# A change to a kernel

A Trainium2 kernel in Tile for eight cores. Each change is traced through the code before it is run; then its result is given, and at the end why.

## The inputs

From the reference program:

~~~python
kernel_name = 'mk_xattn_ffn_d1_seqx_r4_75c39f'
~~~

The reference program's inputs, by name, type and shape, before any split over the cores:

~~~text
x: bfloat16 [8, 256, 512]
ctx_2048: bfloat16 [8, 256, 512]
L0_xattn_theta_w: bfloat16 [128, 256]
L0_xattn_theta_b: bfloat16 [128]
L0_xattn_phi_w: bfloat16 [128, 256]
L0_xattn_phi_b: bfloat16 [128]
L0_xattn_g_w: bfloat16 [128, 256]
L0_xattn_g_b: bfloat16 [128]
L0_xattn_ln_gamma: bfloat16 [128, 512]
L0_xattn_ln_beta: bfloat16 [128, 512]
L0_xattn_out_w: bfloat16 [256, 128]
L0_xattn_out_b: bfloat16 [256]
L0_ffn_gate_w: bfloat16 [32, 512]
L0_ffn_w_gate: bfloat16 [32, 512, 192]
L0_ffn_w_up: bfloat16 [32, 512, 192]
L0_ffn_w_down: bfloat16 [32, 192, 512]
~~~

## The kernel

This version passes the check below.

~~~python
import numpy as np
import concourse.bass as bass
import concourse.tile as tile
from concourse import mybir
from concourse.libnrt import PhysicalAddress, get_dma_mask_from_physical, logical_to_physical_core_id
from concourse.dve_ops import TENSOR_TENSOR_REDUCE
BF = mybir.dt.bfloat16
F16 = mybir.dt.float16
F32 = mybir.dt.float32
I32 = mybir.dt.int32
ACT = mybir.ActivationFunctionType
ALU = mybir.AluOpType
AX = mybir.AxisListType
PE = mybir.EngineType.PE
ACTE = mybir.EngineType.Activation
DVE = mybir.EngineType.DVE
POOL = mybir.EngineType.Pool
SP = mybir.EngineType.SP
CORES = ("core_a", "core_b", "hbm")
NE = 32
NS = 2048
WIN = 256
EPS = 1e-5
PARTS = ((0, 0, 256), (0, 256, 256), (1, 0, 256), (1, 256, 256))
GROUPS = (((1, 4), (4, 8)), ((1, 4), (4, 8)), ((1, 4), (4, 8)), ((1, 3), (3, 5), (5, 8)))
YW = NS + 2 * WIN
def input_shard_spec():
    return {"x": (CORES, None, None), "ctx_2048": (CORES, None, None)}
def kernel(tc, ins, outs):
    nc = tc.nc
    out = outs[0]
    x_d, c_d = ins["x"], ins["ctx_2048"]
    wg_d, wu_d, wd_d = ins["L0_ffn_w_gate"], ins["L0_ffn_w_up"], ins["L0_ffn_w_down"]
    before = (np.arange(32)[:, None] < np.arange(32)[None, :]).astype(np.float16)
    tri32 = np.concatenate([np.tile(before, (1, 3)), np.eye(32, 96, 1) * (np.arange(96) < 32)], 1).astype(np.float16)
    quarter = np.where((np.arange(96) < 32) | (np.arange(96) == 64), 1.0, 0.25)[:, None]
    small = np.concatenate([np.broadcast_to(-512.0 * np.arange(4, dtype=np.float32), (96, 4)), quarter], 1)
    c_tri32 = nc.inline_tensor(tri32, name="c_tri32")
    c_slot = nc.inline_tensor(np.arange(1, NS + 1, dtype=np.float16)[None, :].copy(), name="c_slot")
    c_small = nc.inline_tensor(np.ascontiguousarray(small, dtype=np.float32), name="c_small")
    import contextlib
    with contextlib.ExitStack() as es:
        const = es.enter_context(tc.sbuf_pool(name="const", bufs=1))
        wpool = es.enter_context(tc.sbuf_pool(name="wts", bufs=12))
        wcp = es.enter_context(tc.sbuf_pool(name="wcp", bufs=3))
        front = es.enter_context(contextlib.ExitStack())
        early = front.enter_context(tc.sbuf_pool(name="early", bufs=1))
        def ct(shape, dt, name):
            return const.tile(shape, dt, name=name)
        x_sb = early.tile([128, 2, 512], BF, name="x_sb")
        c_sb = early.tile([128, 2, 512], BF, name="c_sb")
        wraw = early.tile([128, 3, 256], BF, name="wraw")
        tri_sb = ct([128, 640], F16, "tri_sb")
        id16 = tri_sb[:, 0:128]
        tri = [tri_sb[:, 128 + 256 * t:384 + 256 * t] for t in range(2)]
        owraw = early.tile([128, 2, 128], BF, name="owraw")
        gwraw = early.tile([32, 512], BF, name="gwraw")
        bias_bf = ct([128, 5], BF, "bias_bf")
        gam = early.tile([128, 512], BF, name="gam")
        bet = early.tile([128, 512], BF, name="bet")
        tri32_sb = ct([32, 192], F16, "tri32_sb")
        io512 = ct([128, 512], F16, "io512")
        io256 = io512[:, 1:1 + WIN]
        slot_sb = ct([1, NS], F16, "slot_sb")
        small_sb = ct([96, 5], F32, "small_sb")
        warm = ct([128, 1], F32, "warm")
        eye_sb = ct([128, 384], BF, "eye_sb")
        idb = eye_sb[:, 128:256]
        wide = [eye_sb[:, 128:384], eye_sb[:, 0:256]]
        nc.sync.dma_start(out=x_sb[:, 0, :], in_=x_d[0, 0:128, :])
        nc.scalar.dma_start(out=x_sb[:, 1, :], in_=x_d[0, 128:256, :])
        wsrc = [ins[f"L0_xattn_{nm}_w"] for nm in ("phi", "theta", "g")]
        nc.scalar.dma_start(out=wraw[:, 1, :], in_=wsrc[1][:, :])
        nc.sync.dma_start(out=wraw[:, 0, :], in_=wsrc[0][:, :])
        nc.sync.dma_start(out=c_sb[:], in_=c_d[0].rearrange("(t p) f -> p t f", p=128))
        nc.sync.dma_start(out=wraw[:, 2, :], in_=wsrc[2][:, :])
        nc.gpsimd.memset(eye_sb[:], 0.0)
        nc.gpsimd.affine_select(out=idb, in_=idb, pattern=[[-1, 128]], compare_op=ALU.not_equal, fill=1.0, base=0,
                                channel_multiplier=1)
        for i, nm in enumerate(("theta_b", "phi_b", "g_b")):
            nc.gpsimd.dma_start(out=bias_bf[:, i:i + 1], in_=ins[f"L0_xattn_{nm}"].rearrange("(p o) -> p o", o=1))
        nc.gpsimd.tensor_copy(out=id16, in_=idb)
        nc.vector.memset(warm[:], 0.0)
        zero = early.tile([128, 512], BF, name="zero")
        nc.vector.memset(zero[:], 0.0)
        nc.scalar.activation(out=warm[:], in_=warm[:], func=ACT.Exp)
        ones16 = ct([128, 1], F16, "ones16")
        nc.vector.memset(ones16[:], 1.0)
        mhalf = ct([128, 2], F32, "mhalf")
        nc.vector.memset(mhalf[:], -0.5)
        onesf = ct([128, 128], F32, "onesf")
        nc.vector.memset(onesf[:], 1.0 / 128.0)
        bias = ct([128, 5], F32, "bias")
        two = ct([128, 1], F32, "two")
        nc.vector.memset(two[:], -2.0)
        gbe = ct([128, 2], F32, "gbe")
        gb2 = ct([128, 2], F32, "gb2")
        mones = ct([128, 128], F32, "mones")
        nc.vector.memset(mones[:], -1.0 / 128.0)
        wgrp = []
        for g in range(NE // 2):
            e0 = 2 * g
            wg = wpool.tile([128, 2, 768], BF, name="wg")
            wu = wpool.tile([128, 2, 768], BF, name="wu")
            wd1 = wpool.tile([128, 2, 512], BF, name="wd1")
            wd2 = wpool.tile([128, 512], BF, name="wd2")
            step = 2 if g < NE // 2 - 4 else 1
            for j in range(0, 2, step):
                js, ej = slice(j, j + step), slice(e0 + j, e0 + j + step)
                nc.sync.dma_start(out=wg[:, js], in_=wg_d[ej].rearrange("e (p k) i -> p e (k i)", k=4))
                nc.sync.dma_start(out=wu[:, js], in_=wu_d[ej].rearrange("e (p k) i -> p e (k i)", k=4))
                nc.sync.dma_start(out=wd1[:, js], in_=wd_d[ej, 0:128, :].rearrange("e i h -> i e h"))
                for i in range(j, j + step):
                    nc.sync.dma_start(out=wd2[64 * i:64 * i + 64, :], in_=wd_d[e0 + i, 128:192, :])
            wgrp.append((wg, wu, wd1, wd2))
            if g == 0:
                nc.sync.dma_start(out=owraw[:], in_=ins["L0_xattn_out_w"].rearrange("(p t) l -> p t l", t=2))
                nc.sync.dma_start(out=gwraw[:], in_=ins["L0_ffn_gate_w"][:, :])
                nc.sync.dma_start(out=gam[:], in_=ins["L0_xattn_ln_gamma"][:, :])
            elif g == 1:
                nc.sync.dma_start(out=bet[:], in_=ins["L0_xattn_ln_beta"][:, :])
                for t in range(2):
                    nc.sync.dma_start(out=bias_bf[:, 3 + t:4 + t],
                                      in_=ins["L0_xattn_out_b"][t * 128:(t + 1) * 128].rearrange("(p o) -> p o", o=1))
            elif g == 2:
                nc.sync.dma_start(out=tri32_sb[:], in_=c_tri32[:, :])
                nc.sync.dma_start(out=small_sb[:], in_=c_small[:, :])
                nc.sync.dma_start(out=slot_sb[:], in_=c_slot[:, :])
        x2 = ct([128, 2, 512], F32, "x2")
        xn2 = ct([128, 2, 4, 128], F16, "xn2")
        M32 = ct([128, 2, 32], F16, "M32")
        Z96 = ct([128, 2, 96], F16, "Z96")
        w16 = ct([128, 2, 33], F16, "w16")
        wdf = ct([128, 2, 32], F32, "wdf")
        G96 = ct([96, 256], F16, "G96")
        E96 = ct([96, NS], F16, "E96")
        m8 = ct([128, 2, 8], F32, "m8")
        rep = ct([128, 2, NE], F32, "rep")
        zl = ct([128, 2, NE], F32, "zl")
        ex = ct([128, 2, NE], F32, "ex")
        ssum = ct([128, 2, 2], F32, "ssum")
        offc = ct([96, 4], F32, "offc")
        nf = ct([96, 2], F32, "nf")
        n16 = ct([32, 1], F16, "n16")
        tbl = [ct([1, 32], I32, "tbl0"), ct([1, 64], I32, "tbl1")]
        tbn, tbo = [tbl[1][:].rearrange("o (q k i) -> o k q i", k=2, i=4)[:, k] for k in range(2)]
        pos = ct([128, 2, NE], F32, "pos")
        def consts(eng, vals):
            rs = {}
            for v in vals:
                r = eng.alloc_register(f"c{v}_{eng.engine}".replace(".", "_"))
                eng.reg_mov(r, v)
                rs[v] = r
            return rs
        c_pe = consts(nc.tensor, (1,))
        c_ac = consts(nc.scalar, (0, 1, 2, WIN, YW))
        c_dv = consts(nc.vector, (0, 1, 2, WIN, YW))
        wcs = {}
        h2buf = [[const.tile([128, WIN], BF, name=f"h2_{j}_{b}") for b in range(2)] for j in range(2)]
        def third(g):
            wg, wu, _, _ = wgrp[g]
            wc = wcp.tile([128, 8, 128], BF, name="wc")
            step = 2 if g < NE // 2 - 4 else 1
            for j in range(0, 2, step):
                for i, w in enumerate((wg, wu)):
                    nc.gpsimd.tensor_copy(out=wc[:, 4 * j:4 * j + 4 * step, 64 * i:64 * i + 64],
                                          in_=w[:, j:j + step].rearrange("p e (k i) -> p (e k) i", k=4)[:, :, 128:192])
            wcs[g] = wc
        xpe = {}
        def loadm(i, a, engine, lo, hi, cnt=4):
            _, vals = nc.values_load_multi_w_load_instructions(
                tbl[i][0:1, a:a + cnt], engines=[engine], min_val=lo, max_val=hi,
                skip_runtime_bounds_check_because="counts of a one-hot mask over 256 tokens, 8 per token")
            return vals
        def shapes_pe(e0, cnt):
            one = (c_pe[1], c_pe[1])
            n = loadm(0, e0, PE, 1, WIN, cnt)
            for i in range(0, cnt, 4):
                rg = [nc.tensor.shape_register(e0 + i + v) for v in range(4)]
                nc.tensor.move_shape(rg, [[(c_pe[1], v), one, one, one] for v in n[i:i + 4]])
                for v in range(4):
                    xpe[e0 + i + v] = rg[v]
        with tc.sbuf_pool(name="att", bufs=1) as att, tc.psum_pool(name="aps", bufs=3) as aps, \
                tc.psum_pool(name="apt", bufs=1) as apt, tc.psum_pool(name="ap1", bufs=1) as ap1, \
                tc.sbuf_pool(name="awk", bufs=4) as awk, \
                tc.manual_schedule(engines={PE, ACTE, DVE, POOL}):
            def at(shape, dt, name):
                return att.tile(shape, dt, name=name)
            st, mv = at([128, 2, 6], F32, "st"), at([128, 2, 2], F32, "mv")
            rs = [at([128, 1], F32, f"rs{t}") for t in range(2)]
            rs2 = ct([128, 2], F32, "rs2")
            wT = [at([128, 2, 128], BF, f"wT{i}") for i in range(3)]
            xn = [at([128, 512], F16, f"xn{t}") for t in range(2)]
            th, ph = at([128, 512], F16, "th"), at([128, 512], F16, "ph")
            g_sb = at([128, 4, 128], F16, "g_sb")
            PT = [at([128, 4, 128], F16, f"PT{t}") for t in range(4)]
            stx = at([128, 4, 6], F32, "stx")
            owT, gwT = at([128, 256], F16, "owT"), at([128, 4, 32], F16, "gwT")
            gsum, gwc = at([32, 1], F32, "gsum"), at([32, 512], F16, "gwc")
            px = [ap1.tile([128, 512], F32, name=f"px{t}") for t in range(2)]
            pstx = [ap1.tile([128, 2, 128], F32, name=f"pstx{a}") for a in range(2)]
            def bank(name, shape=(128, 512), dt=F32):
                return aps.tile(list(shape), dt, name=name, tag="ps")
            def rstd(t, src):
                nc.vector.bn_stats(out=st[:, t, :], in_=src)
                nc.vector.bn_aggr(out=mv[:, t, :], in_=st[:, t, :])
                nc.vector.tensor_scalar(out=rs[t][:], in0=mv[:, t, 1:2], scalar1=EPS, scalar2=None, op0=ALU.add)
                nc.gpsimd.tensor_tensor(out=rs[t][:], in0=rs[t][:], in1=mhalf[:, 0:1], op=ALU.pow)
            def turn_w(i):
                pt = bank("ptw", (128, 2, 128), BF)
                for k in range(2):
                    nc.tensor.transpose(pt[:, k, :], wraw[:, i, k * 128:(k + 1) * 128], idb)
                nc.scalar.activation(out=wT[i][:], in_=pt[:], func=ACT.Copy)
            def busy(n, w=512):
                for _ in range(n):
                    nc.tensor.matmul(px[1][:, 0:w], lhsT=zero[:, 0:128], rhs=zero[:, 0:w], start=True, stop=True)
            busy(6)
            turn_w(1)
            turn_w(0)
            busy(1)
            rstd(0, x_sb[:, 0, :])
            rstd(1, x_sb[:, 1, :])
            nc.gpsimd.tensor_copy(out=bias[:, 0:3], in_=bias_bf[:, 0:3])
            for i, f in enumerate((1.0, 2.0)):
                nc.gpsimd.tensor_scalar(out=gbe[:, i:i + 1], in0=bias_bf[:, 2:3], scalar1=f, scalar2=None, op0=ALU.mult)
            nc.gpsimd.tensor_copy(out=gb2[:, 0:1], in_=gbe[:, 0:1])
            nc.gpsimd.tensor_tensor(out=gb2[:, 1:2], in0=gbe[:, 0:1], in1=gbe[:, 0:1], op=ALU.mult)
            nc.gpsimd.tensor_scalar(out=gb2[:, 1:2], in0=gb2[:, 1:2], scalar1=EPS, scalar2=None, op0=ALU.add)
            for t in range(2):
                nc.vector.tensor_scalar(out=xn[t][:], in0=x_sb[:, t, :], scalar1=mv[:, t, 0:1], scalar2=rs[t][:],
                                        op0=ALU.subtract, op1=ALU.mult)
            ps = bank("ps")
            for k in range(2):
                nc.tensor.matmul(ps[:], lhsT=wT[1][:, k, :], rhs=c_sb[:, k, :], start=(k == 0), stop=(k == 1))
            nc.scalar.activation(out=th[:], in_=ps[:], func=ACT.Identity, bias=bias[:, 0:1])
            for c in range(2):
                cs = slice(256 * c, 256 * c + 256)
                ps = bank("ps", (128, 256))
                for k in range(2):
                    nc.tensor.matmul(ps[:], lhsT=wT[0][:, k, :], rhs=xn[k][:, cs], start=(k == 0), stop=(k == 1))
                if c:
                    nc.scalar.activation(out=ph[:, cs], in_=ps[:], func=ACT.Identity, bias=bias[:, 1:2])
                else:
                    nc.vector.tensor_scalar(out=ph[:, cs], in0=ps[:], scalar1=bias[:, 1:2], scalar2=None, op0=ALU.add)
            turn_w(2)
            psg = apt.tile([128, 512], F32, name="psg", tag="ptr")
            def gx():
                for s in range(4):
                    for k in range(2):
                        nc.tensor.matmul(psg[:, s * 128:(s + 1) * 128], lhsT=xn[k][:, s * 128:(s + 1) * 128],
                                         rhs=wT[2][:, k, :], start=(k == 0), stop=(k == 1))
            S, P, nms, sms, dia = {}, {}, {}, {}, {}
            def score(t):
                S[t] = bank("ps")
                nc.tensor.matmul(S[t][:], lhsT=th[:, t * 128:(t + 1) * 128], rhs=ph[:], start=True, stop=True)
            def rowmax(t):
                nms[t] = awk.tile([128, 1], F32, name="nm")
                nc.vector.tensor_reduce(out=nms[t][:], in_=S[t][:], axis=AX.X, op=ALU.max, negate=True)
            def expo(t):
                sms[t] = awk.tile([128, 1], F32, name="sm")
                P[t] = awk.tile([128, 512], F16, name="P")
                nc.scalar.activation(out=P[t][:], in_=S[t][:], func=ACT.Exp, bias=nms[t][:], accum_out=sms[t][:])
            def normal(t):
                nc.vector.reciprocal(out=sms[t][:], in_=sms[t][:])
                dia[t] = awk.tile([128, 128], F16, name="dia")
                nc.vector.tensor_scalar(out=dia[t][:], in0=id16, scalar1=sms[t][:], scalar2=None, op0=ALU.mult)
            pts = {}
            def flip(t):
                pts[t] = bank("ptp", (128, 4, 128)) if t else apt.tile([128, 4, 128], F32, name="ptp0", tag="ptr")
                for s in range(4):
                    nc.tensor.matmul(pts[t][:, s, :], lhsT=P[t][:, s * 128:(s + 1) * 128], rhs=dia[t][:],
                                     start=True, stop=True)
            def flipped(t):
                if t == 1:
                    nc.vector.tensor_copy(out=PT[t][:], in_=pts[t][:])
                else:
                    nc.scalar.activation(out=PT[t][:], in_=pts[t][:], func=ACT.Copy)
            def mix(t):
                dst = pstx[t % 2][:, t // 2, :]
                for s in range(4):
                    nc.tensor.matmul(dst, lhsT=g_sb[:, s, :], rhs=PT[t][:, s, :], start=(s == 0), stop=(s == 3))
            def mixstat(t):
                nc.vector.bn_stats(out=stx[:, t, :], in_=pstx[t % 2][:, t // 2, :])
            def resid(t):
                for k, src in enumerate((x_sb, c_sb)):
                    nc.tensor.matmul(px[t][:], lhsT=idb, rhs=src[:, t, :], start=(k == 0), stop=False)
            score(0)
            score(1)
            gx()
            rowmax(0)
            rowmax(1)
            expo(0)
            nc.scalar.activation(out=g_sb[:].rearrange("p a b -> p (a b)"), in_=psg[:], func=ACT.Copy)
            expo(1)
            score(2)
            rowmax(2)
            busy(2)
            score(3)
            expo(2)
            normal(0)
            rowmax(3)
            third(0)
            for j in range(2):
                for b in range(2):
                    nc.gpsimd.memset(h2buf[j][b][:], 0.0)
            nc.gpsimd.memset(tri_sb[:, 128:640], 1.0)
            for t in range(2):
                nc.gpsimd.affine_select(out=tri[t], in_=tri[t], pattern=[[1, 256]], compare_op=ALU.is_gt, fill=0.0,
                                        base=-128 * t, channel_multiplier=-1)
            nc.gpsimd.iota(io512[:], pattern=[[1, 512]], base=0, channel_multiplier=0,
                           allow_small_or_imprecise_dtypes=True)
            busy(1)
            flip(0)
            flipped(0)
            expo(3)
            normal(1)
            flip(1)
            normal(2)
            flipped(1)
            flip(2)
            flipped(2)
            mix(0)
            mixstat(0)
            normal(3)
            busy(1)
            mix(1)
            psm = apt.tile([128, 2], F32, name="psm", tag="ptr")
            nc.tensor.matmul(psm[:], lhsT=onesf[:], rhs=gb2[:], start=True, stop=False)
            flip(3)
            mixstat(1)
            flipped(3)
            busy(1)
            mix(2)
            mixstat(2)
            nc.scalar.activation(out=gwc[:], in_=gwraw[:], func=ACT.Copy, scale=-1.0 / 512, accum_out=gsum[:])
            nc.scalar.activation(out=gwc[:], in_=gwraw[:], func=ACT.Identity, bias=gsum[:])
            pt = bank("ptr2", (128, 256), BF)
            for t in range(2):
                nc.tensor.transpose(pt[:, t * 128:(t + 1) * 128], owraw[:, t, :], idb)
            nc.scalar.activation(out=owT[:].rearrange("l (p t) -> l t p", t=2),
                                 in_=pt[:].rearrange("l (t p) -> l t p", t=2), func=ACT.Copy)
            mix(3)
            mixstat(3)
            nc.scalar.activation(out=warm[:], in_=sms[3][:], func=ACT.Silu)
            pT = {}
            def residT(k):
                pT[k] = bank("pT", (128, 256)) if k < 3 else apt.tile([128, 256], F32, name="pT3", tag="ptr")
                for i in range(4):
                    nc.tensor.matmul(pT[k][:], lhsT=(x_sb, c_sb)[i // 2][:, i % 2, k * 128:(k + 1) * 128],
                                     rhs=wide[i % 2], start=(i == 0), stop=False)
            residT(0)
            resid(0)
            mw = at([128, 3], F32, "mw")
            nc.vector.bn_aggr(out=mw[:, 0:2], in_=stx[:].rearrange("p a b -> p (a b)"))
            nc.vector.scalar_tensor_tensor(out=mw[:, 2:3], in0=mw[:, 0:1], scalar=gbe[:, 1:2], in1=mw[:, 0:1],
                                           op0=ALU.add, op1=ALU.mult)
            nc.tensor.matmul(psm[:], lhsT=onesf[:], rhs=mw[:, 0:2], start=False, stop=False)
            nc.tensor.matmul(psm[:, 1:2], lhsT=onesf[:], rhs=mw[:, 2:3], start=False, stop=True)
            residT(1)
            residT(2)
            mq, nmu = at([128, 2], F32, "mq"), at([128, 1], F32, "nmu")
            nv, mg = at([128, 1], F32, "nv"), at([128, 1], F32, "mg")
            nc.vector.tensor_copy(out=mq[:], in_=psm[:])
            nc.vector.tensor_scalar(out=nmu[:], in0=psm[:, 0:1], scalar1=-1.0, scalar2=None, op0=ALU.mult)
            nc.vector.tensor_tensor(out=mg[:], in0=psm[:, 0:1], in1=gbe[:, 0:1], op=ALU.subtract)
            nc.vector.scalar_tensor_tensor(out=nv[:], in0=mq[:, 0:1], scalar=nmu[:], in1=mq[:, 1:2],
                                           op0=ALU.mult, op1=ALU.add)
            nc.gpsimd.tensor_tensor(out=nv[:], in0=nv[:], in1=mhalf[:, 0:1], op=ALU.pow)
            pt = apt.tile([128, 4, 32], F16, name="ptr3", tag="ptr")
            for k in range(4):
                nc.tensor.transpose(pt[:, k, :], gwc[:, k * 128:(k + 1) * 128], id16[0:32, 0:32])
            nc.scalar.activation(out=gwT[:], in_=pt[:], func=ACT.Copy)
            resid(1)
            residT(3)
            tx = [at([128, 2, 128], F32, f"tx{a}") for a in range(2)]
            h = at([128, 2, 2, 128], F16, "h")
            gv, bv = [v[:].rearrange("p (b a c) -> p a b c", a=2, c=128) for v in (gam, bet)]
            for a in range(2):
                nc.vector.scalar_tensor_tensor(out=tx[a][:], in0=pstx[a][:], scalar=mg[:], in1=gv[:, a],
                                               op0=ALU.subtract, op1=ALU.mult)
            for a in range(2):
                nc.vector.scalar_tensor_tensor(out=tx[a][:], in0=tx[a][:], scalar=nv[:], in1=bv[:, a],
                                               op0=ALU.mult, op1=ALU.add)
                nc.scalar.activation(out=h[:, a], in_=tx[a][:], func=ACT.Relu)
            pxTs = [at([128, 256], F16, f"pxT{k}") for k in range(4)]
            for t in range(2):
                nc.tensor.matmul(px[t][:], lhsT=owT[:, t * 128:(t + 1) * 128], rhs=h[:].rearrange("p a b c -> p b a c"), start=False, stop=True)
            for k in (0, 2, 1, 3):
                nc.tensor.matmul(pT[k][:], lhsT=h[:, k % 2, k // 2, :], rhs=owT[:], start=False, stop=True)
                nc.scalar.activation(out=pxTs[k][:], in_=pT[k][:], func=ACT.Copy)
            pl = [ap1.tile([128, NE], F32, name=f"pl{t}", tag=f"pstx{t}") for t in range(2)]
            for t in range(2):
                for i, k in enumerate((0, 2, 1, 3)):
                    nc.tensor.matmul(pl[t][:], lhsT=pxTs[k][:, t * 128:(t + 1) * 128], rhs=gwT[:, k, :],
                                     start=(i == 0), stop=(i == 3))
            nc.gpsimd.tensor_copy(out=bias[:, 3:5], in_=bias_bf[:, 3:5])
            v2, nb2 = at([128, 2], F32, "v2"), at([128, 2], F32, "nb2")
            for t in range(2):
                nc.vector.bn_stats(out=st[:, t, :], in_=px[t][:])
            for t in range(2):
                nc.vector.bn_aggr(out=mv[:, t, :], in_=st[:, t, :])
            for t in (1, 0):
                nc.scalar.activation(out=x2[:, t, :], in_=px[t][:], func=ACT.Identity, bias=bias[:, 3 + t:4 + t])
            nc.vector.tensor_scalar(out=v2[:], in0=mv[:, :, 1], scalar1=EPS, scalar2=None, op0=ALU.add)
            nc.gpsimd.tensor_tensor(out=rs2[:], in0=v2[:], in1=mhalf[:], op=ALU.pow)
            nc.gpsimd.tensor_scalar(out=nb2[:, 0:1], in0=mv[:, 0, 0:1], scalar1=rs2[:, 0:1], scalar2=-1.0,
                                    op0=ALU.mult, op1=ALU.mult)
            for t in range(2):
                nc.vector.max(out=m8[:, t, :], in_=pl[t][:])
            nm8 = at([128, 2], F32, "nm8")
            nc.gpsimd.tensor_scalar(out=nm8[:], in0=m8[:, :, 0], scalar1=-1.0, scalar2=None, op0=ALU.mult)
            third(1)
            for t in range(2):
                nc.vector.match_replace(out=rep[:, t, :], in_to_replace=m8[:, t, :], in_values=pl[t][:],
                                        imm_value=-3e38)
            nc.vector.tensor_scalar(out=M32[:], in0=rep[:], scalar1=-1e38, scalar2=None, op0=ALU.is_lt)
            pr = bank("pr")
            for t in range(2):
                nc.tensor.matmul(pr[0:1, 0:32], lhsT=ones16[:], rhs=M32[:, t, :], start=(t == 0), stop=(t == 1))
            pp = bank("pp", (128, 2, NE))
            for t in range(2):
                for u in range(2):
                    nc.tensor.matmul(pp[:, t, :], lhsT=tri[u][:, t * 128:(t + 1) * 128], rhs=M32[:, u, :],
                                     start=(u == 0), stop=(u == 1))
            pq = [px[t][:].rearrange("q (p k) -> q k p", k=4) for t in range(2)]
            nc.vector.tensor_scalar(out=xn2[:, 1], in0=pq[1], scalar1=mv[:, 1, 0:1], scalar2=rs2[:, 1:2],
                                    op0=ALU.subtract, op1=ALU.mult)
            nc.vector.tensor_scalar(out=tbl[0][:], in0=pr[0:1, 0:32], scalar1=1.0, scalar2=None, op0=ALU.max)
            shapes_pe(0, 4)
            nc.vector.scalar_tensor_tensor(out=pos[:], in0=pp[:], scalar=1.0, in1=M32[:], op0=ALU.add,
                                           op1=ALU.mult)
            nc.scalar.activation(out=xn2[:, 0], in_=pq[0], func=ACT.Identity, bias=nb2[:, 0:1], scale=rs2[:, 0:1])
            for t in range(2):
                nc.scalar.activation(out=zl[:, t, :], in_=pl[t][:], func=ACT.Identity, bias=nm8[:, t:t + 1])
        front.close()
        with tc.sbuf_pool(name="moe", bufs=1) as moe, tc.sbuf_pool(name="mwk", bufs=3) as mwk:
            yT = [moe.tile([128, 2, YW], BF, name=f"yT{i}") for i in range(2)]
            fin = [moe.tile([128, n], BF, name=f"fin{i}") for i, (_, _, n) in enumerate(PARTS)]
            with tc.psum_pool(name="eps", bufs=1) as eps, tc.sbuf_pool(name="hwk", bufs=2) as hwk:
                xgp = [eps.tile([128, 2, WIN], F32, name=f"xg{i}") for i in range(2)]
                ABp = [eps.tile([128, 2, WIN], F32, name=f"AB{i}") for i in range(2)]
                Cp = [eps.tile([128, 2, WIN], F32, name=f"C{i}") for i in range(2)]
                py = [eps.tile([128, 2, WIN], F32, name=f"py{i}") for i in range(2)]
                sh = {}
                def regs(eng, q, per):
                    b = 16 * (q % 2)
                    return [[eng.shape_register(b + per * i + v) for v in range(per)] for i in range(4)]
                xrow, xpair, xdv = {}, {}, {}
                xmove = [{}, {}]
                def shapes0():
                    nd = loadm(0, 0, DVE, 1, WIN)
                    one = (c_dv[1], c_dv[1])
                    for i, r in enumerate(regs(nc.vector, 0, 3)):
                        nc.vector.move_shape(r[0:1], [[(c_dv[1], nd[i]), one, one, one]])
                        xdv[i], xmove[1][i] = r[0], r[1:3]
                        onehot(i)
                    na = loadm(0, 0, ACTE, 1, WIN)
                    one = (c_ac[1], c_ac[1])
                    for i, r in enumerate(regs(nc.scalar, 0, 4)):
                        nc.scalar.move_shape(r[0:2], [[(c_ac[1], na[i]), one, one, one],
                                                      [(c_ac[1], na[i]), (c_ac[WIN], c_ac[2]), one, one]])
                        xrow[i], xpair[i], xmove[0][i] = r[0], r[1], r[2:4]
                    return na, nd
                def window(c, n, o):
                    one = (c[1], c[1])
                    return [[(c[1], n), (c[WIN], c[2]), (c[0], c[2]), one],
                            [(c[1], n), (c[YW], c[2]), (o, c[2]), one]]
                def offsets0(ns):
                    for w, (eng, c) in enumerate(((nc.scalar, c_ac), (nc.vector, c_dv))):
                        o = loadm(1, 4, eng.engine, 1, NS + WIN)
                        for i in range(4):
                            eng.move_shape(xmove[w][i], window(c, ns[w][i], o[i]))
                vals = {}
                def load(q, cnt):
                    for w, eng in enumerate((nc.scalar, nc.vector)):
                        v = loadm(1, 8 * q, eng.engine, 1, NS + WIN, 8 * cnt)
                        for i in range(cnt):
                            vals[w, q + i] = v[8 * i:8 * i + 4], v[8 * i + 4:8 * i + 8]
                def shapes(q):
                    n, o = vals[0, q]
                    one = (c_ac[1], c_ac[1])
                    for i, r in enumerate(regs(nc.scalar, q, 4)):
                        nc.scalar.move_shape(r, [[(c_ac[1], n[i]), one, one, one],
                                                 [(c_ac[1], n[i]), (c_ac[WIN], c_ac[2]), one, one],
                                                 *window(c_ac, n[i], o[i])])
                        e = 4 * q + i
                        xrow[e], xpair[e], xmove[0][e] = r[0], r[1], r[2:4]
                    n, o = vals[1, q]
                    one = (c_dv[1], c_dv[1])
                    for i, r in enumerate(regs(nc.vector, q, 3)):
                        nc.vector.move_shape(r, [[(c_dv[1], n[i]), one, one, one], *window(c_dv, n[i], o[i])])
                        xdv[4 * q + i], xmove[1][4 * q + i] = r[0], r[1:3]
                Pes, xTs, hs = {}, {}, {}
                def onehot(e):
                    Pe = hwk.tile([128, 2, WIN], BF, name="Pe", bufs=4)
                    va = xdv[e]
                    for t in range(2):
                        nc.vector.tensor_scalar(out=Pe[:, t, :].shape_from_register(va),
                                                in0=io256[:].shape_from_register(va),
                                                scalar1=pos[:, t, e:e + 1], scalar2=None, op0=ALU.is_equal)
                    Pes[e] = Pe
                def gather(e):
                    rp = xpe[e]
                    for k in range(4):
                        for t in range(2):
                            nc.tensor.matmul(xgp[k // 2][:, k % 2, :].shape_from_register(rp), lhsT=xn2[:, t, k, :],
                                             rhs=Pes[e][:, t, :].shape_from_register(rp),
                                             start=(t == 0), stop=(t == 1))
                    xT = hwk.tile([128, 4, WIN], BF, name="xT", bufs=3)
                    for i in range(2):
                        nc.scalar.activation(out=xT[:, 2 * i:2 * i + 2, :].shape_from_register(xpair[e]),
                                             in_=xgp[i][:].shape_from_register(xpair[e]), func=ACT.Copy)
                    xTs[e] = xT
                def gateup(e):
                    g, j = divmod(e, 2)
                    wg, wu, _, _ = wgrp[g]
                    rp, ra, va = xpe[e], xrow[e], xdv[e]
                    AB, C = ABp[e % 2], Cp[e % 2][:, 0, :]
                    rhs = [xTs[e][:, k, :].shape_from_register(rp) for k in range(4)]
                    for dst, w in ((AB[:, 0, :], wg), (AB[:, 1, :], wu), (C, None)):
                        for k in range(4):
                            lhsT = wcs[g][:, 4 * j + k, :] if w is None else w[:, j, k * 192:k * 192 + 128]
                            nc.tensor.matmul(dst.shape_from_register(rp), lhsT=lhsT, rhs=rhs[k],
                                             start=(k == 0), stop=(k == 3))
                    s1 = hwk.tile([128, WIN], BF, name="s1")
                    s2 = hwk.tile([128, WIN], BF, name="s2")
                    h1 = hwk.tile([128, WIN], BF, name="h1")
                    h2 = h2buf[j][g % 2]
                    hb = slice(64 * j, 64 * j + 64)
                    lo, hi = slice(0, 64), slice(64, 128)
                    nc.scalar.activation(out=s1[:].shape_from_register(ra),
                                         in_=AB[:, 0, :].shape_from_register(ra), func=ACT.Silu)
                    nc.scalar.activation(out=s2[hi].shape_from_register(ra),
                                         in_=C[lo, :].shape_from_register(ra), func=ACT.Silu)
                    nc.vector.custom_op(TENSOR_TENSOR_REDUCE, out=h1[:].shape_from_register(va),
                                        in0=s1[:].shape_from_register(va),
                                        in1=AB[:, 1, :].shape_from_register(va), s1=1.0)
                    nc.vector.custom_op(TENSOR_TENSOR_REDUCE, out=h2[hb, :].shape_from_register(va),
                                        in0=s2[hi, :].shape_from_register(va),
                                        in1=C[hi, :].shape_from_register(va), s1=1.0)
                    hs[e] = (h1, h2)
                def down(e):
                    g, j = divmod(e, 2)
                    _, _, wd1, wd2 = wgrp[g]
                    rp = xpe[e]
                    h1, h2 = hs[e]
                    for m in range(4):
                        ms = slice(m * 128, m * 128 + 128)
                        nc.tensor.matmul(py[m // 2][:, m % 2, :].shape_from_register(rp), lhsT=wd1[:, j, ms],
                                         rhs=h1[:].shape_from_register(rp), start=True, stop=False)
                        nc.tensor.matmul(py[m // 2][:, m % 2, :].shape_from_register(rp), lhsT=wd2[:, ms],
                                         rhs=h2[:].shape_from_register(rp), start=False, stop=True)
                def evac(e):
                    for i in range(2):
                        ri, ro = xmove[i][e]
                        dst = yT[i][:].shape_from_register(ro)
                        src = py[i][:].unsqueeze(1).broadcast_to([128, 10, 2, WIN]).shape_from_register(ri)
                        if i:
                            nc.vector.tensor_copy(out=dst, in_=src)
                        else:
                            nc.scalar.activation(out=dst, in_=src, func=ACT.Copy)
                V = nc.vector
                stp = {}
                def table_mm(e):
                    q = Cp[(e + 1) % 2][:, 1, :]
                    if e == 1:
                        for i in range(2):
                            nc.tensor.matmul(q[0:96, i:i + 1], lhsT=tri32_sb[:, 96 * i:96 * i + 96], rhs=n16[:],
                                             start=True, stop=True)
                        nc.scalar.activation(out=nf[:], in_=q[0:96, 0:2], func=ACT.Copy)
                    elif e == 11:
                        for t in range(2):
                            nc.tensor.matmul(q[0:96, t * 128:(t + 1) * 128], lhsT=Z96[:, t, :], rhs=id16,
                                             start=True, stop=True)
                        nc.scalar.activation(out=G96[:], in_=q[0:96, :], func=ACT.Identity, bias=nf[:, 1:2],
                                             scale=small_sb[:, 4:5])
                def table_op(e):
                    if e == 0:
                        for t in range(2):
                            V.tensor_scalar(out=zl[:, t, :], in0=zl[:, t, :], scalar1=rs2[:, t:t + 1], scalar2=-1.0,
                                            op0=ALU.mult, op1=ALU.add)
                    elif e == 1:
                        nc.scalar.activation(out=ex[:], in_=zl[:], func=ACT.Silu)
                    elif e == 2:
                        V.tensor_scalar(out=offc[:], in0=small_sb[:, 0:4], scalar1=nf[:, 0:1], scalar2=None, op0=ALU.add)
                        V.tensor_tensor(out=zl[:], in0=zl[:], in1=ex[:], op=ALU.subtract)
                    elif e == 3:
                        V.reciprocal(out=zl[:], in_=zl[:])
                    elif e == 4:
                        V.tensor_tensor(out=ex[:], in0=ex[:], in1=zl[:], op=ALU.mult)
                    elif e == 5:
                        V.tensor_reduce(out=ssum[:, :, 0], in_=ex[:], axis=AX.X, op=ALU.add)
                        nc.gpsimd.tensor_tensor(out=ex[:], in0=ex[:], in1=M32[:], op=ALU.mult)
                    elif e == 6:
                        V.tensor_reduce(out=ssum[:, :, 1], in_=ex[:], axis=AX.X, op=ALU.add)
                    elif e == 7:
                        V.scalar_tensor_tensor(out=ssum[:, :, 0], in0=ssum[:, :, 0], scalar=1e-9,
                                               in1=ssum[:, :, 1], op0=ALU.mult, op1=ALU.max)
                        V.reciprocal(out=ssum[:, :, 1], in_=ssum[:, :, 0])
                        for t in range(2):
                            nc.gpsimd.tensor_scalar(out=w16[:, t, 1:33], in0=ex[:, t, :], scalar1=ssum[:, t, 1:2],
                                                    scalar2=None, op0=ALU.mult)
                        nc.gpsimd.tensor_tensor(out=wdf[:], in0=w16[:, :, 1:33], in1=w16[:, :, 0:32], op=ALU.subtract)
                        nc.gpsimd.tensor_copy(out=Z96[:, :, 32:64], in_=wdf[:])
                        nc.gpsimd.tensor_tensor(out=Z96[:, :, 65:96], in0=wdf[:, :, 1:32], in1=Z96[:, :, 33:64],
                                                op=ALU.subtract)
                    if e in (8, 11, 15, 19):
                        c = (e - 7) // 4
                        cs = slice(c * 512, c * 512 + 512)
                        V.tensor_scalar(out=E96[:, cs], in0=io512[0:96, :], scalar1=offc[:, c:c + 1], scalar2=None,
                                        op0=ALU.is_ge)
                        nc.gpsimd.tensor_copy(out=E96[0:1, cs], in_=slot_sb[:, cs])
                wxs = moe.tile([128, 16, 256], F16, name="wxs")
                def slot_match(j, bank):
                    q = Cp[bank][:, 1, :]
                    nc.tensor.matmul(q, lhsT=E96[:, j * 128:(j + 1) * 128], rhs=G96[:], start=True, stop=True)
                    a = hwk.tile([128, 256], F32, name="sw", bufs=8)
                    nc.scalar.activation(out=a[:], in_=q, func=ACT.Abs, scale=4.0, bias=two[:, 0:1])
                    (nc.gpsimd if j % 3 == 0 or j in (1, 14) else nc.vector).tensor_scalar(
                        out=wxs[:, j, :], in0=a[:], scalar1=2.0, scalar2=2.0, op0=ALU.min, op1=ALU.subtract)
                flat = [t[:].rearrange("p a b -> p (a b)") for t in (*xgp, *ABp, *Cp, *py)]
                acc = flat[2:6]
                ring = [flat[0], flat[1], flat[6], flat[7]]
                ys = {}
                def turn(j, bank):
                    pt = bank.bitcast(BF)[:, 0:512]
                    for m in range(4):
                        nc.tensor.transpose(pt[:, m * 128:(m + 1) * 128],
                                            yT[m // 2][:, m % 2, WIN + j * 128:WIN + (j + 1) * 128], idb)
                    return lambda eng: turned(j, pt, eng)
                def turned(j, pt, eng):
                    y = mwk.tile([128, 512], BF, name="y", bufs=16)
                    if eng is nc.scalar:
                        eng.activation(out=y[:], in_=pt, func=ACT.Copy)
                    else:
                        eng.tensor_copy(out=y[:], in_=pt)
                    ys[j] = y
                def combine(j, i):
                    t, c, n = PARTS[i]
                    nc.tensor.matmul(acc[i][:, c:c + n], lhsT=wxs[:, j, t * 128:(t + 1) * 128], rhs=ys[j][:, c:c + n],
                                     start=(j == 0), stop=(j == 15))
                with tc.manual_schedule(engines={PE, ACTE, DVE, POOL}):
                    pn = ABp[1][0:32, 1, 0:1]
                    for t in range(2):
                        nc.tensor.matmul(pn, lhsT=M32[:, t, :], rhs=ones16[:], start=(t == 0), stop=(t == 1))
                    n0 = shapes0()
                    nc.vector.tensor_copy(out=n16[:], in_=pn)
                    gather(0)
                    gather(1)
                    po = ABp[1][0:1, 1, 32:64]
                    nc.tensor.matmul(po, lhsT=n16[:], rhs=tri32_sb[:, 0:32], start=True, stop=True)
                    nc.vector.tensor_scalar(out=tbo, in0=po.rearrange("o (q i) -> o q i", i=4), scalar1=float(WIN), scalar2=None, op0=ALU.add)
                    offsets0(n0)
                    nc.gpsimd.tensor_copy(out=tbn, in_=tbl[0][:].rearrange("o (q i) -> o q i", i=4))
                    nc.gpsimd.memset(Z96[:, :, 0:1], -1.0)
                    nc.gpsimd.memset(w16[:, :, 0:1], 0.0)
                    nc.gpsimd.tensor_tensor(out=Z96[:, :, 1:32], in0=pos[:, :, 1:32], in1=pos[:, :, 0:31], op=ALU.subtract)
                    nc.gpsimd.tensor_copy(out=Z96[:, :, 64:65], in_=pos[:, :, 0:1])
                    for e in range(NE):
                        if e in (1, 13):
                            shapes_pe(e + 3, 12 if e == 1 else 16)
                        gateup(e)
                        table_mm(e)
                        spare = Cp[(e + 1) % 2][:, 1, :]
                        late = []
                        if 12 <= e < 27 or e == 30:
                            slot_match(min(e - 12, 15), (e + 1) % 2)
                        if e + 2 < NE:
                            gather(e + 2)
                        else:
                            if e == NE - 1:
                                for j in range(2):
                                    combine(j, 0)
                                late.append((turn(7, spare), nc.vector))
                            for i, eng in enumerate((nc.scalar, nc.vector)):
                                late.append((turn((3, 5)[e - 30] + i, flat[i]), eng))
                        if 27 <= e < 30:
                            turn(e - 27, spare)(nc.vector)
                        if e >= 1:
                            down(e - 1)
                            evac(e - 1)
                        for fn, eng in late[-2:] + late[:-2]:
                            fn(eng)
                        if e % 4 == 0 and e // 4 + 1 < NE // 4:
                            q = e // 4 + 1
                            if q % 2:
                                load(q, min(2, 8 - q))
                            shapes(q)
                        if e + 4 < NE:
                            onehot(e + 4)
                        table_op(e)
                        if e % 2 == 0 and e // 2 + 2 < NE // 2:
                            third(e // 2 + 2)
                    for j in range(2, 5):
                        combine(j, 0)
                    down(NE - 1)
                    evac(NE - 1)
                    for j in range(5):
                        combine(j, 1)
                    for j in range(5, 8):
                        combine(j, 0)
                    combine(5, 1)
                    for j in range(8, 16):
                        turn(j, ring[j % 4])(nc.vector if j % 2 else nc.scalar)
                        if j >= 11:
                            combine(j - 3, 0)
                    for i, (t, c, n) in enumerate(PARTS):
                        cs = slice(c, c + n)
                        if i == 0:
                            for j in range(6, 9):
                                combine(j, 1)
                        for j in range((13, 9, 0, 0)[i], 16):
                            combine(j, i)
                        nc.vector.tensor_tensor(out=fin[i][:], in0=x2[:, t, cs], in1=acc[i][:, cs], op=ALU.subtract)
            with tc.sbuf_pool(name="xch", bufs=1) as xpool:
                every = xpool.tile([128, 8, 1024], BF, name="every")
                with tc.collective(replica_groups=[list(range(8))], shared_outs=[every[:]], sems=sum(map(len, GROUPS))) as cc:
                    pool_sems = iter(cc.sems)
                    recv = [[next(pool_sems) for _ in gs] for gs in GROUPS]
                    for arm in tc.SwitchCoreId([POOL, SP, ACTE], n=128):
                        rank = arm.logical % 8
                        phys = [logical_to_physical_core_id(arm.logical - rank + r, arm.node_id_4) for r in range(8)]
                        masks = [get_dma_mask_from_physical(phys[r], phys[0]) for r in range(8)]
                        dst = PhysicalAddress.from_phys(phys[0], node_id=arm.node_id_4)
                        if not rank:
                            cc.wait_entry_barrier(synchronizes=[every[:]])
                        for i, (t, c, n) in enumerate(PARTS):
                            ts, cs = slice(t * 128, t * 128 + 128), slice(c, c + n)
                            es = slice(512 * t + c, 512 * t + c + n)
                            if rank:
                                cc.remote_dma(every[:, rank, es], fin[i][:], remote_sem=recv[i][sum(rank >= b for _, b in GROUPS[i])],
                                              pid=dst.pnc, routing_id=dst.rid, dma_engine_mask=masks[rank])
                                continue
                            nc.sync.dma_start(out=out[0, ts, cs], in_=fin[i][:])
                            for q, (a, b) in enumerate(GROUPS[i]):
                                cc.wait_inc(recv[i][q], sum(bin(masks[r]).count("1") for r in range(a, b)),
                                            acquire=[every[:, a:b, es]])
                                (nc.scalar, nc.sync)[q % 2].dma_start(
                                    out=out[a:b, ts, cs].rearrange("r p c -> p r c"), in_=every[:, a:b, es])
~~~

## The check

Each version is built for the chip and then run in the instruction-level simulator with its race detector on. The run must end, and the outputs must be finite and agree with the reference within bounds. A version can fail by a data race, a semaphore race, a deadlock, NaN or inf, wrong values, a read of memory that it has not written, or a refusal by the build. The simulator fills memory that was never written with NaN and refuses most reads of bytes that still belong to an earlier tile. Tile gives a tile its slot at its first write; tiles of one tag take their slots in the order in which the code first writes them, while other ready work may be reordered; a deadlock over slots is found when the kernel is built.

## Change 1, to the kernel above

~~~diff
--- before.py
+++ after.py
@@ -97,11 +97,12 @@
         gb2 = ct([128, 2], F32, "gb2")
         mones = ct([128, 128], F32, "mones")
         nc.vector.memset(mones[:], -1.0 / 128.0)
-        wgrp = []
+        wgrp, thirds = [], []
         for g in range(NE // 2):
             e0 = 2 * g
-            wg = wpool.tile([128, 2, 768], BF, name="wg")
-            wu = wpool.tile([128, 2, 768], BF, name="wu")
+            wgu = wpool.tile([128, 2, 2, 768], BF, name="wgu")
+            wg, wu = wgu[:, 0], wgu[:, 1]
+            thirds.append(wgu[:].rearrange("p w e (k i) -> p w e k i", i=192)[:, :, :, :, 128:192])
             wd1 = wpool.tile([128, 2, 512], BF, name="wd1")
             wd2 = wpool.tile([128, 512], BF, name="wd2")
             step = 2 if g < NE // 2 - 4 else 1
@@ -155,17 +156,7 @@
         c_pe = consts(nc.tensor, (1,))
         c_ac = consts(nc.scalar, (0, 1, 2, WIN, YW))
         c_dv = consts(nc.vector, (0, 1, 2, WIN, YW))
-        wcs = {}
         h2buf = [[const.tile([128, WIN], BF, name=f"h2_{j}_{b}") for b in range(2)] for j in range(2)]
-        def third(g):
-            wg, wu, _, _ = wgrp[g]
-            wc = wcp.tile([128, 8, 128], BF, name="wc")
-            step = 2 if g < NE // 2 - 4 else 1
-            for j in range(0, 2, step):
-                for i, w in enumerate((wg, wu)):
-                    nc.gpsimd.tensor_copy(out=wc[:, 4 * j:4 * j + 4 * step, 64 * i:64 * i + 64],
-                                          in_=w[:, j:j + step].rearrange("p e (k i) -> p (e k) i", k=4)[:, :, 128:192])
-            wcs[g] = wc
         xpe = {}
         def loadm(i, a, engine, lo, hi, cnt=4):
             _, vals = nc.values_load_multi_w_load_instructions(
@@ -299,7 +290,6 @@
             expo(2)
             normal(0)
             rowmax(3)
-            third(0)
             for j in range(2):
                 for b in range(2):
                     nc.gpsimd.memset(h2buf[j][b][:], 0.0)
@@ -409,7 +399,6 @@
                 nc.vector.max(out=m8[:, t, :], in_=pl[t][:])
             nm8 = at([128, 2], F32, "nm8")
             nc.gpsimd.tensor_scalar(out=nm8[:], in0=m8[:, :, 0], scalar1=-1.0, scalar2=None, op0=ALU.mult)
-            third(1)
             for t in range(2):
                 nc.vector.match_replace(out=rep[:, t, :], in_to_replace=m8[:, t, :], in_values=pl[t][:],
                                         imm_value=-3e38)
@@ -519,7 +508,7 @@
                     rhs = [xTs[e][:, k, :].shape_from_register(rp) for k in range(4)]
                     for dst, w in ((AB[:, 0, :], wg), (AB[:, 1, :], wu), (C, None)):
                         for k in range(4):
-                            lhsT = wcs[g][:, 4 * j + k, :] if w is None else w[:, j, k * 192:k * 192 + 128]
+                            lhsT = thirds[g][:, :, j, k, :] if w is None else w[:, j, k * 192:k * 192 + 128]
                             nc.tensor.matmul(dst.shape_from_register(rp), lhsT=lhsT, rhs=rhs[k],
                                              start=(k == 0), stop=(k == 3))
                     s1 = hwk.tile([128, WIN], BF, name="s1")
@@ -689,8 +678,6 @@
                         if e + 4 < NE:
                             onehot(e + 4)
                         table_op(e)
-                        if e % 2 == 0 and e // 2 + 2 < NE // 2:
-                            third(e // 2 + 2)
                     for j in range(2, 5):
                         combine(j, 0)
                     down(NE - 1)
~~~

### Trace

1. The diff, hunk by hunk.
- Weight loop: tiles `wg` and `wu` (tags "wg", "wu", `[128, 2, 768]` each) become one tile `wgu` `[128, 2, 2, 768]`, tag "wgu". `wg` and `wu` become views of it, and `thirds` collects a strided view of columns 128..191.
- `wcs` and `third` go, so pool `wcp` has no tile left.
- The calls `third(0)`, `third(1)` and the in-loop `third(e // 2 + 2)` go from the Pool stream.
- `gateup`: the third product's stationary operand changes from `wcs[g][:, 4 * j + k, :]` to `thirds[g][:, :, j, k, :]`.

2. Space. Per partition, `wg` and `wu` took 2 * 768 * 2 = 3072 bytes each, 6144 together, times 12 slots. `wgu` takes 2 * 2 * 768 * 2 = 6144 bytes, times 12. The sum is equal, and `wc`, 8 * 128 * 2 = 2048 bytes times 3, is gone. Use falls by 6144 bytes, so no space fault can arise.

3. Do the DMA destinations still name the right bytes? `wg = wgu[:, 0]` has shape `[128, 2, 768]`, and `wg[:, js]` with `js = slice(0, 2)` is `[128, 2, 768]`. The source `wg_d[ej].rearrange("e (p k) i -> p e (k i)", k=4)` is `[128, 2, 768]`. For g = 12 to 15, `step` is 1 and both sides are `[128, 1, 768]`. `wu` lies 1536 elements further on. Partition remains dim 0, so the rule against later dims stepping partitions is not touched. Indexing a view again already has a legal form in `id16[0:32, 0:32]`.

4. Which bytes does the new operand read? `wgu[:].rearrange("p w e (k i) -> p w e k i", i=192)` splits 768 into k = 4, i = 192. The slice 128:192 leaves `[128, 2, 2, 4, 64]`, and `[:, :, j, k, :]` leaves `[128, 2, 64]`. Its offset is 768 j + 192 k + 128, with dims step 1536 count 2 and step 1 count 64.
- e = 0, g = 0, j = 0, k = 0: gate elements 128..191, then 1664..1727, which are up columns 128..191.
- e = 15, g = 7, j = 1, k = 2: offset 768 + 384 + 128 = 1280, then 2816. Gate expert 15 starts at 768 and its k = 2 block at 1152, so 1280 is right.
- e = 31, g = 15, j = 1, k = 3: 768 + 576 + 128 = 1472 to 1535, then 3008 to 3071. The last element of the tile is 3071, so nothing goes out of bounds.

5. Is the column order the one that the readers expect? The removed copy put `wg` in columns 0..63 (`64 * i`, i = 0) and `wu` in 64..127. The new operand runs w slowest, so gate columns come first and up columns next. `C[lo, :]` still enters Silu as the gate and `C[hi, :]` still multiplies as up. The removed destination `4 * j + 4 * step` with k inside matches index 4 j + k, so the contraction slice pairs with the same `rhs[k]`. Values agree exactly, since the copy was bf16 to bf16.

6. Is a stationary operand with two free dims legal? The stationary operand has 2 * 64 = 128 columns, and the destination has 128 partitions. Every other `lhsT` printed has one free dim, so the kernel itself gives no precedent; the `rhs` of the `owT` product, `h[:].rearrange("p a b c -> p b a c")`, has several, but it is the moving one. The Trainium skill's SBUF page encodes an operand as a start address plus step and count pairs in a 4-D layout, and reports runs in which TensorE's bf16 stationary operand was read with an extra later step. That shows such a pattern lowers and executes. The step of 1536 fits the 16-bit step field, and the start is bf16-aligned.

7. Fast weight load is a remaining question here. The Trainium skill's TensorE page says it turns on by itself for 128 non-fp32 weights and splits them into four chunks of 32, with a limit stated for the column step. Here the column step is 1, but chunks start at 0, 32, 1536 and 1568, which is not one uniform chunk step. The page does not say whether such a pattern is refused, loaded slowly, or loaded correctly by chunk. The stated step range is met. This stays an open risk of a build refusal.

8. Who writes the bytes before the PE reads them? The sync DMAs to `wg[:, js]` and `wu[:, js]` write both halves of `wgu`. `thirds[g]` is a view of the same tile, so Tile's tracked read-after-write covers the matmul against both DMAs. Creating the view before the first write resembles `tri`, built before `tri_sb` is filled; addresses are symbolic then. For e = 24, g = 12, j = 0 the view reads only the j = 0 slice, written by the first trip of the `step` = 1 loop.

9. Slots. There are 16 groups and 12 slots. The first write of group 12 needs group 0's `wgu` released, after the last reader, `gateup(1)` on the PE. That matmul waits only on group 0's DMAs and on the gathered tokens. The loads of groups 0 to 11 precede group 12 on the sync queue, and `owraw`, `gam`, `bet`, `tri32_sb` and the rest are queued at g = 0 to 2. Group 15 needs group 3, read last at `gateup(7)`. Until the output stores, a blocked sync queue holds back only later weights, and `gateup(24)` is the first that needs group 12. Also `wd1` of group 12 needs `down(1)`, issued in trip e = 2. No cycle closes. One merged slot releases when both gate and up readers finish, which were adjacent PE instructions already.

10. Removed Pool work. Did any other instruction depend on `third`? Only `wcs` was read, in `gateup`, and that read is replaced. Its waits, on the DMAs before and on PE readers of an earlier `wc`, vanish with it. The Pool neighbours, `h2buf` memsets after `bias` work, `match_replace` inputs such as `nm8`, and `table_op` copies, touch other tiles and keep their tracked dependencies. A search for remaining uses of `wcs` or `third(` in the printed lines finds none; `_, _, wd1, wd2 = wgrp[g]` still unpacks four.

11. The empty pool. `wcp` is opened with `bufs=3` and never allocates. The printed lines show no check on an unused pool, and an allocator with no tile reserves nothing.

12. PSUM. The destination `C` is `Cp[e % 2][:, 0, :]` as before, with `start=(k == 0)` on the first of four. `spare` in the other tile is unchanged, so banks and groups keep their order.

13. Weighing. Bytes, column order, slots and dependencies all close. The riskiest new access is `lhsT = thirds[g][:, :, j, k, :]`, closed for values by the rearrange with `i=192` and for ordering by the DMAs to `wg[:, js]` and `wu[:, js]`. The only doubt is whether the builder rejects a two-run stationary operand, met at build if at all. The forecast is that the version passes.

Verdict before the run: it passes the check (chance of passing: 66 in 100).

### Result

The version was refused by the build.

~~~text
AssertionError: matmul: the stationary operand (lhsT) lowers to [[3072, 128], [1536, 2], [1, 64]], which must be a [K, M] pattern with exactly one free dimension (got 3 dims including the partition dim); slice or rearrange lhsT so its free dims merge (the compiler back end: "RHS AP can only have one free dimension")
~~~

## Trying a fix

The build refuses the operand `lhsT=thirds[g][:, :, j, k, :]`. In the message, 3072 is the element pitch of a `wgu` partition (2 * 2 * 768) and 128 the partitions. Pair 1536, 2 steps from gate to up, and pair 1, 64 is the run of one third. Two runs 1536 apart cannot merge, while a stationary operand may have one free dimension. The line `thirds.append(...)` set this off; the removed `wc` copy had laid both thirds side by side. A repair can place them in adjacent columns as the weights are loaded. Per expert and `k`, a row of 384 can hold gate 0..191, up 128..191, up 0..127. Then 128..255 is the third operand, with no Pool copy. Two 64-column products would also do, but would add matmuls. No other printed `lhsT` has two unmergeable free dimensions.

~~~diff
--- before.py
+++ after.py
@@ -101,7 +101,7 @@
         for g in range(NE // 2):
             e0 = 2 * g
-            wgu = wpool.tile([128, 2, 2, 768], BF, name="wgu")
-            wg, wu = wgu[:, 0], wgu[:, 1]
-            thirds.append(wgu[:].rearrange("p w e (k i) -> p w e k i", i=192)[:, :, :, :, 128:192])
+            wgu = wpool.tile([128, 2, 4, 384], BF, name="wgu")
+            wg, wu = wgu[:, :, :, 0:128], wgu[:, :, :, 256:384]
+            thirds.append(wgu[:, :, :, 128:256])
             wd1 = wpool.tile([128, 2, 512], BF, name="wd1")
             wd2 = wpool.tile([128, 512], BF, name="wd2")
@@ -109,6 +109,10 @@
             for j in range(0, 2, step):
                 js, ej = slice(j, j + step), slice(e0 + j, e0 + j + step)
-                nc.sync.dma_start(out=wg[:, js], in_=wg_d[ej].rearrange("e (p k) i -> p e (k i)", k=4))
-                nc.sync.dma_start(out=wu[:, js], in_=wu_d[ej].rearrange("e (p k) i -> p e (k i)", k=4))
+                for i in range(j, j + step):
+                    gsrc = wg_d[e0 + i].rearrange("(p k) i -> p k i", k=4)
+                    usrc = wu_d[e0 + i].rearrange("(p k) i -> p k i", k=4)
+                    nc.sync.dma_start(out=wgu[:, i, :, 0:192], in_=gsrc)
+                    nc.sync.dma_start(out=wgu[:, i, :, 192:256], in_=usrc[:, :, 128:192])
+                    nc.sync.dma_start(out=wgu[:, i, :, 256:384], in_=usrc[:, :, 0:128])
                 nc.sync.dma_start(out=wd1[:, js], in_=wd_d[ej, 0:128, :].rearrange("e i h -> i e h"))
                 for i in range(j, j + step):
@@ -509,5 +513,5 @@
                     for dst, w in ((AB[:, 0, :], wg), (AB[:, 1, :], wu), (C, None)):
                         for k in range(4):
-                            lhsT = thirds[g][:, :, j, k, :] if w is None else w[:, j, k * 192:k * 192 + 128]
+                            lhsT = thirds[g][:, j, k, :] if w is None else w[:, j, k, :]
                             nc.tensor.matmul(dst.shape_from_register(rp), lhsT=lhsT, rhs=rhs[k],
                                              start=(k == 0), stop=(k == 3))
~~~

Every gate, up and third operand is now 128 adjacent columns, one free dimension. A slot stays at 2 * 4 * 384 * 2 = 6144 bytes. Each expert has three gate and up DMAs, whose destinations cover columns 0..383 once and have three dimensions with the partitions. Gate stays before up in the third product. The new risks are how the builder lowers these strided DMAs and a fault hidden behind the refusal, such as the empty pool; both look small. Chance of passing: 86 in 100.

The patched version passed the check.

The run confirms that the builder accepts the 384-column rows, the strided loads and the empty pool, and that the values agree; the patched version was not run on a chip. The patch cures the fault and still needs no Pool copy. It gives up the two-expert loads of gate and up: groups 0 to 11 now issue six gate and up DMAs each, not two. The unused `wcp` line could go. Two 64-column products remain untested.

## Why change 1 failed

The deciding rule, a single free dimension for the stationary operand, comes from the build's message, which quotes the compiler back end. The Trainium skill's SBUF page reports chip reads of a bf16 stationary operand with an extra later step, but those runs do not decide what this build accepts. Before the change, `wcs[g][:, 4 * j + k, :]` kept the rule, because `third` had packed both pieces before the matmul read them.

On a chip. The build refuses this version, so no program exists and nothing reaches a chip.

The trace in hindsight. Step 6 went wrong. It asked "Is a stationary operand with two free dims legal?", saw that every other printed `lhsT` has one free dim, and closed with "That shows such a pattern lowers and executes". It carried measured chip reads over to this build's operand check.

Step 7 came nearer: chunks at 0, 32, 1536 and 1568 have no uniform step. It left this as "an open risk of a build refusal", tied to fast weight load and not to the operand's form, and step 13 still forecast a pass. The sentence "The stated step range is met" holds only inside each run: from column 63 to column 64 the step is 1536 - 63 = 1473 elements, above the stated 1,024.

Printed evidence pointed the other way: `third` copied 64-column pieces into `wc` side by side, and only the moving operand `h[:].rearrange("p a b c -> p b a c")` was found with several free dims.

Step 10 names `nm8` as an input of `match_replace`. `nm8` is written on Pool, but `match_replace`, issued on `nc.vector`, reads `m8` and `pl[t]`. In step 9, "waits only" is too strong for `gateup(1)`: it also writes `ABp[1]`, whose columns `po` are read first on `nc.vector` for `tbo`. That wait closes no cycle, since `tri32_sb` is loaded at g = 2. The byte counts, offsets and column order in steps 2 to 5 hold. The patched version keeps the slot size and the gate-first order that they found, and moves the packing into the loads.

To carry over. When a change alters the view that `lhsT` reads, for instance by removing a packing copy, write out the lowered step and count pairs and check that the free dims merge into one; a moving operand with several free dims is no precedent for the stationary one.
